# A change to a kernel

A Trainium2 kernel in Tile for eight cores. Each change is traced through the code before it is run; then its result is given, and at the end why.

## The reference

~~~python
import numpy as np
import jax
import jax.numpy as jnp
def _softmax(x, axis=-1):
    return jax.nn.softmax(x, axis=axis)
def _gelu(x):
    return jax.nn.gelu(x, approximate=True)
def _silu(x):
    return jax.nn.silu(x)
def _sigmoid(x):
    return jax.nn.sigmoid(x)
def _layernorm(x, axis=-1, eps=1e-05):
    m = jnp.mean(x, axis=axis, keepdims=True)
    v = jnp.var(x, axis=axis, keepdims=True)
    return (x - m) / jnp.sqrt(v + eps)
def _scatter_add(tgt, idx, src, axis=0):
    return tgt.at[idx].add(src)
def _segment_sum(src, seg, n):
    return jax.ops.segment_sum(src, seg, n)
kernel_name = 'mk_seq_preln_d1_jaxref_r8_2a67a3'
def setup_float32(seed: int=0):
    np.random.seed(seed)
    _w = jnp.asarray
    def _L0_attn_setup():
        import jax, jax.numpy as jnp
        import numpy as np
        EMBED_DIM = 128
        NUM_HEADS = 16
        HEAD_DIM = EMBED_DIM // NUM_HEADS
        NUM_DECAYS = 2
        BATCH = 2
        SEQ = 256
        W_SCALE = 0.02
        key = jax.random.key(0)
        ks = jax.random.split(key, 12)
        d = EMBED_DIM
        inp = {'x': jax.random.normal(ks[0], (BATCH, SEQ, d), dtype=jnp.float32), 'Wq': jax.random.normal(ks[1], (d, d), dtype=jnp.float32) * W_SCALE, 'bq': jnp.zeros((d,), dtype=jnp.float32), 'Wk': jax.random.normal(ks[2], (d, d), dtype=jnp.float32) * W_SCALE, 'bk': jnp.zeros((d,), dtype=jnp.float32), 'Wv': jax.random.normal(ks[3], (d, d), dtype=jnp.float32) * W_SCALE, 'bv': jnp.zeros((d,), dtype=jnp.float32), 'Wo': jax.random.normal(ks[4], (d, d), dtype=jnp.float32) * W_SCALE, 'bo': jnp.zeros((d,), dtype=jnp.float32), 'decay_params': jax.random.uniform(ks[5], (NUM_HEADS, NUM_DECAYS), dtype=jnp.float32), 'mix_weights': jax.random.normal(ks[6], (NUM_HEADS, NUM_DECAYS), dtype=jnp.float32)}
        return inp
    _L0_attn_in = _L0_attn_setup()
    def _L0_ffn_setup():
        import jax, jax.numpy as jnp
        import numpy as np
        TOP_P = 0.8
        B, T, H, F, E = (2, 256, 128, 512, 8)
        key = jax.random.key(0)
        k0, k1, k2, k3 = jax.random.split(key, 4)
        x = jax.random.normal(k0, (B, T, H), jnp.float32)
        Wr = jax.random.normal(k1, (H, E), jnp.float32) * 0.02
        br = jnp.zeros((E,), jnp.float32)
        W1 = jax.random.normal(k2, (E, H, F), jnp.float32) * 0.02
        b1 = jnp.zeros((E, F), jnp.float32)
        W2 = jax.random.normal(k3, (E, F, H), jnp.float32) * 0.02
        b2 = jnp.zeros((E, H), jnp.float32)
        return {'x': x, 'Wr': Wr, 'br': br, 'W1': W1, 'b1': b1, 'W2': W2, 'b2': b2}
    _L0_ffn_in = _L0_ffn_setup()
    _d = {'L0_attn_x': _L0_attn_in['x'], 'L0_attn_Wq': _L0_attn_in['Wq'], 'L0_attn_bq': _L0_attn_in['bq'], 'L0_attn_Wk': _L0_attn_in['Wk'], 'L0_attn_bk': _L0_attn_in['bk'], 'L0_attn_Wv': _L0_attn_in['Wv'], 'L0_attn_bv': _L0_attn_in['bv'], 'L0_attn_Wo': _L0_attn_in['Wo'], 'L0_attn_bo': _L0_attn_in['bo'], 'L0_attn_decay_params': _L0_attn_in['decay_params'], 'L0_attn_mix_weights': _L0_attn_in['mix_weights'], 'L0_ffn_Wr': _L0_ffn_in['Wr'], 'L0_ffn_br': _L0_ffn_in['br'], 'L0_ffn_W1': _L0_ffn_in['W1'], 'L0_ffn_b1': _L0_ffn_in['b1'], 'L0_ffn_W2': _L0_ffn_in['W2'], 'L0_ffn_b2': _L0_ffn_in['b2']}
    _x0 = _d['L0_attn_x']
    _d['L0_attn_x'] = jax.random.normal(jax.random.fold_in(jax.random.key(0), 1), (1, 2048, 128), dtype=_x0.dtype)
    del _x0
    return _d
def reference_float32(L0_attn_x, L0_attn_Wq, L0_attn_bq, L0_attn_Wk, L0_attn_bk, L0_attn_Wv, L0_attn_bv, L0_attn_Wo, L0_attn_bo, L0_attn_decay_params, L0_attn_mix_weights, L0_ffn_Wr, L0_ffn_br, L0_ffn_W1, L0_ffn_b1, L0_ffn_W2, L0_ffn_b2):
    def _L0_attn_ref(x, Wq, bq, Wk, bk, Wv, bv, Wo, bo, decay_params, mix_weights):
        import jax, jax.numpy as jnp
        import numpy as np
        EMBED_DIM = 128
        NUM_HEADS = 16
        HEAD_DIM = EMBED_DIM // NUM_HEADS
        NUM_DECAYS = 2
        BATCH = 2
        SEQ = 256
        W_SCALE = 0.02
        B, S, _ = x.shape
        H, D = (NUM_HEADS, HEAD_DIM)
        def proj(W, b):
            return (jnp.einsum('bse,fe->bsf', x, W) + b).reshape(B, S, H, D).transpose(0, 2, 1, 3)
        q = proj(Wq, bq)
        k = proj(Wk, bk)
        v = proj(Wv, bv)
        attn_scores = jnp.einsum('bhqd,bhkd->bhqk', q, k) / jnp.sqrt(jnp.float32(D))
        t = jnp.arange(S, dtype=jnp.float32)
        time_diffs = jnp.abs(t[:, None] - t[None, :])
        dp = jnp.clip(decay_params, 0.01, 0.9999)
        decay_masks = dp[:, :, None, None] ** time_diffs[None, None, :, :]
        mix = jax.nn.softmax(mix_weights, axis=-1)
        decay_mask = jnp.einsum('hnqk,hn->hqk', decay_masks, mix)
        attn_scores = attn_scores * decay_mask[None]
        attn_probs = jax.nn.softmax(attn_scores, axis=-1)
        out = jnp.einsum('bhqk,bhkd->bhqd', attn_probs, v)
        out = out.transpose(0, 2, 1, 3).reshape(B, S, H * D)
        return jnp.einsum('bse,fe->bsf', out, Wo) + bo
    def _L0_ffn_ref(x, Wr, br, W1, b1, W2, b2):
        import jax, jax.numpy as jnp
        import numpy as np
        TOP_P = 0.8
        B, T, H, F, E = (2, 256, 128, 512, 8)
        probs = jax.nn.softmax(x @ Wr + br, axis=-1)
        sorted_idx = jnp.argsort(-probs, axis=-1)
        sorted_probs = jnp.take_along_axis(probs, sorted_idx, axis=-1)
        cum = jnp.cumsum(sorted_probs, axis=-1)
        mask = cum < TOP_P
        mask = mask.at[..., 0].set(True)
        inv = jnp.argsort(sorted_idx, axis=-1)
        keep = jnp.take_along_axis(mask, inv, axis=-1)
        gate = probs * keep
        h = jax.nn.relu(jnp.einsum('bth,ehf->betf', x, W1) + b1[None, :, None, :])
        y = jnp.einsum('betf,efh->beth', h, W2) + b2[None, :, None, :]
        return jnp.einsum('bte,beth->bth', gate, y)
    x = L0_attn_x
    x = x + _L0_attn_ref(_layernorm(x, axis=-1), L0_attn_Wq, L0_attn_bq, L0_attn_Wk, L0_attn_bk, L0_attn_Wv, L0_attn_bv, L0_attn_Wo, L0_attn_bo, L0_attn_decay_params, L0_attn_mix_weights)
    x = x + _L0_ffn_ref(_layernorm(x, axis=-1), L0_ffn_Wr, L0_ffn_br, L0_ffn_W1, L0_ffn_b1, L0_ffn_W2, L0_ffn_b2)
    return x
_drawn_inputs = setup_float32
def setup_float32(seed=0):
    import zlib
    import numpy as np
    out = dict(_drawn_inputs(seed))
    spreads = {'L0_attn_bq': (0.0, 0.8),
     'L0_attn_bk': (0.0, 0.8),
     'L0_attn_bv': (0.0, 0.378),
     'L0_attn_bo': (0.0, 0.1),
     'L0_ffn_br': (0.0, 0.389),
     'L0_ffn_b1': (0.0, 0.8),
     'L0_ffn_b2': (0.0, 0.268)}
    factors = {'L0_attn_Wq': 8.0,
     'L0_attn_Wk': 8.0,
     'L0_attn_Wv': 8.0,
     'L0_attn_decay_params': 8.0,
     'L0_attn_mix_weights': 8.0,
     'L0_ffn_W1': 2.807}
    for name, (base, spread) in spreads.items():
        noise = np.random.default_rng([zlib.crc32(name.encode()), seed]).standard_normal(out[name].shape)
        drawn = base * np.exp(spread * noise) if base else spread * noise
        out[name] = jnp.asarray(drawn.astype(out[name].dtype))
    for name, factor in factors.items():
        out[name] = (out[name] * factor).astype(out[name].dtype)
    return out
def setup_inputs():
    return {k: jnp.asarray(v).astype(jnp.bfloat16) for k, v in setup_float32(0).items()}
def reference(**inputs):
    out = reference_float32(**{k: v.astype(jnp.float32) for k, v in inputs.items()})
    return jax.tree.map(lambda v: v.astype(jnp.bfloat16), out)
~~~

## The kernel

This version passes the check below. Parts that the changes do not touch are left out, as marked.

~~~python
import numpy as np
import ml_dtypes
import concourse.bass as bass
from concourse import mybir
from concourse.bass_isa import ReduceOp
DT = mybir.dt
BF = DT.bfloat16
F32 = DT.float32
ALU = mybir.AluOpType
AF = mybir.ActivationFunctionType
AX = mybir.AxisListType
ET = mybir.EngineType
PSUM = bass.MemoryType.PSUM
S, E, H, D, NX, FF = 2048, 128, 16, 8, 8, 512
P = 128
RS8 = float(1.0 / np.sqrt(8.0))
JUNK = 0
LO, HI = 1e-27, 1e36
SHIFT = -40.0
def input_shard_spec():
    return {}
def _head(T, g, hh):
    return 2 * (4 * T + g) + hh
def _constants():
    perm = np.zeros((P, 2, P), np.float32)
    hs = np.zeros((32, 2, 2, P), np.float32)
# ... lines 27 to 58 left out
def kernel(tc, ins, outs):
# ... lines 60 to 67 left out
    mscr = nc.dram_tensor("mscr", [H, 256], BF, kind="Internal")
    with (
        tc.sbuf_pool(name="c", bufs=1) as cp,
        tc.sbuf_pool(name="w", bufs=2) as wp,
        tc.sbuf_pool(name="pp", bufs=8) as pp,
        tc.tile_pool(name="ps_s", bufs=3, space=PSUM) as pss,
        tc.tile_pool(name="ps_a", bufs=1, space=PSUM) as psa,
        tc.tile_pool(name="ps_m", bufs=1, space=PSUM) as psm,
    ):
        _body(tc, nc, ins, x, out, hsd, c1d, seld, etd, mscr, cp, wp, pp, pss, psa, psm)
def _body(tc, nc, ins, x, out, hsd, c1d, seld, etd, mscr, cp, wp, pp, pss, psa, psm):
    nvec, nact, npe, npool, nsp = nc.vector, nc.scalar, nc.tensor, nc.gpsimd, nc.sync
    WARM = 0
    def ps_tile(shape, dt=F32, name="pm", warm=0):
        warm = warm and WARM
        if not warm:
            return psm.tile(shape, dt, name=name, tag="pm")
        t = psm.tile([P, 512], F32, name=name, tag="pm")
        keep_warm(t, warm)
        n = int(np.prod(shape[1:]))
        v = t[: shape[0], 0:n]
        if len(shape) == 3:
            v = v.rearrange("p (a b) -> p a b", a=shape[1])
        return v
    def keep_warm(t, k, n=512):
        for _ in range(k):
            npe.matmul(t[:, 0:n], junk[:, 0:P], junk[:, 0:n], start=True, stop=True)
    def sp_tile(name="sp"):
        return pss.tile([P, 2, 512], F32, name=name, tag="sp")
    pro = tc.manual_schedule(engines={ET.PE, ET.Activation, ET.DVE})
    pro.__enter__()
    junk = cp.tile([P, 512], BF, name="junk")
    nvec.memset(junk[:], 0.0)
    spid = nsp.partition_id()
    vpid = nvec.partition_id()
    side = [nvec.snap(((vpid + r) & 8) >> 3) for r in range(8)]
    xr = [cp.tile([P, 2, E], BF, name=f"x{r}") for r in range(8)]
    def load_x(r):
        b = nsp.snap(((spid + r) & 7) * 256) if r else nsp.snap(spid * 256)
        nsp.dma_start(out=xr[r][:], in_=x[bass.ds(b, 256), :].rearrange("(t p) e -> p t e", p=P))
    NC1 = c1d.shape[1]
    c1 = cp.tile([P, NC1], BF, name="c1")
    dpm = cp.tile([32, 2], BF, name="dpm")
    hs = cp.tile([32, 4, P], BF, name="hs_sel")
    brb = cp.tile([P, 2], BF, name="brb")
    et = cp.tile([P, 8], F32, name="et")
    wnat = cp.tile([P, 4, E], BF, name="wnat")
    bcol = cp.tile([P, 1], BF, name="bcol")
    nact.dma_start(out=c1[:], in_=c1d[:, :])
    nact.dma_start(out=hs[:], in_=hsd[:, :].rearrange("p (a b) -> p a b", a=4))
    nact.dma_start(out=dpm[:, 0:1], in_=ins["L0_attn_decay_params"].rearrange("h n -> (h n)").unsqueeze(1))
    nact.dma_start(out=dpm[:, 1:2], in_=ins["L0_attn_mix_weights"].rearrange("h n -> (h n)").unsqueeze(1))
    nact.preload_act_table_set("natural_log_exp_and_others")
    load_x(0)
    npool.dma_start(out=wnat[:, 1, :], in_=ins["L0_attn_Wq"][:, :])
    npool.dma_start(out=wnat[:, 0, :], in_=ins["L0_attn_Wk"][:, :])
    load_x(1)
    npool.dma_start(out=brb[:, 1:2], in_=ins["L0_attn_bk"][:].unsqueeze(1))
    npool.dma_start(out=brb[:, 0:1], in_=ins["L0_attn_bq"][:].unsqueeze(1))
    load_x(2)
    nsp.dma_start(out=wnat[:, 2, :], in_=ins["L0_attn_Wv"][:, :])
    nsp.dma_start(out=et[:], in_=etd[bass.ds(spid, 1), :].to_broadcast([P, 8]))
    for r in range(3, 8):
        load_x(r)
    nsp.dma_start(out=wnat[:, 3, :], in_=ins["L0_attn_Wo"][:, :])
    nsp.dma_start(out=bcol[:, 0:1], in_=ins["L0_attn_bv"][:].unsqueeze(1))
    sel = cp.tile([P, 2, 2, P], BF, name="sel")
    w1 = cp.tile([P, NX, FF], BF, name="w1")
    w2 = cp.tile([P, NX, 4, E], BF, name="w2")
    wr = cp.tile([P, NX], BF, name="wr")
    brow = cp.tile([1, E + NX], BF, name="brow")
    b1n = cp.tile([32, P], BF, name="b1n")
    b2n = cp.tile([NX, E], BF, name="b2n")
    nsp.dma_start(out=sel[:], in_=seld[:, :].rearrange("p (a b c) -> p a b c", a=2, b=2))
    nsp.dma_start(out=brow[:, 0:E], in_=ins["L0_attn_bo"][:].unsqueeze(0))
    nsp.dma_start(out=brow[:, E : E + NX], in_=ins["L0_ffn_br"][:].unsqueeze(0))
    nsp.dma_start(out=b1n[:], in_=ins["L0_ffn_b1"].rearrange("e (c p) -> (e c) p", p=P))
    nsp.dma_start(out=b2n[:], in_=ins["L0_ffn_b2"][:, :])
    nsp.dma_start(out=wr[:], in_=ins["L0_ffn_Wr"][:, :])
    nsp.dma_start(out=w1[:], in_=ins["L0_ffn_W1"].rearrange("e h f -> h e f"))
    nsp.dma_start(out=w2[:], in_=ins["L0_ffn_W2"].rearrange("e (c p) h -> p e c h", p=P))
    o = 0
    def cslice(n):
        nonlocal o
        r = c1[:, o : o + n]
        o += n
        return r
    ident = cslice(P)
    c_perm = cslice(2 * P)
# ... lines 157 to 159 left out
    eps = cp.tile([P, 1], F32, name="eps")
    nvec.memset(eps[:], 1e-5)
    mhalf = cp.tile([P, 2], F32, name="mhalf")
    nvec.memset(mhalf[:], -0.5)
    onesc = cp.tile([P, 1], BF, name="onesc")
    nvec.memset(onesc[:], 1.0)
    ones1 = cp.tile([1, P], BF, name="ones1")
    nvec.memset(ones1[:], 1.0)
    it = cp.tile([P, 2, 258], F32, name="it")
    npool.iota(it[:, 0, :], pattern=[[1, 258]], base=0, channel_multiplier=0, allow_small_or_imprecise_dtypes=True)
    npool.iota(it[:, 1, :], pattern=[[-1, 258]], base=257, channel_multiplier=0, allow_small_or_imprecise_dtypes=True)
    def ln_stats(nt, tiles, tag, act=False):
        st = wp.tile([P, nt, 6], F32, name="bst", tag="bst" + tag, bufs=4)
        mv = wp.tile([P, nt, 2], F32, name="bmv", tag="bmv" + tag, bufs=4)
        rs = wp.tile([P, nt], F32, name="rs", tag="rs" + tag, bufs=4)
        for i, t in enumerate(tiles):
            nvec.bn_stats(out=st[:, i, :], in_=t)
        for i in range(nt):
            nvec.bn_aggr(out=mv[:, i, :], in_=st[:, i, :])
        if act:
            nact.activation(rs[:], mv[:, :, 1], AF.Ln, bias=eps[:])
            nact.activation(rs[:], rs[:], AF.Exp, scale=-0.5)
        else:
            npool.tensor_scalar(out=rs[:], in0=mv[:, :, 1], scalar1=1e-5, scalar2=None, op0=ALU.add)
            npool.tensor_tensor(out=rs[:], in0=rs[:], in1=mhalf[:, 0:nt], op=ALU.pow)
        return mv, rs
    XN, XT, KT, VT = {}, {}, {}, {}
    pos1, pos2 = {}, {}
    def at(d, n, f):
        d.setdefault(n, []).append(f)
    HALF = {3: 1, 4: 2, 5: 3}
    def prep_ln(r, fast):
        MV[r] = ln_stats(2, [xr[r][:, i, :] for i in range(2)], "1", act=fast)
        prep_norm(r, npool, (0,) if r in HALF else (0, 1))
        if r in HALF:
            at(pos2, HALF[r], lambda: prep_norm(r, nvec, (1,)))
    MV = {}
    def prep_norm(r, eng, part=(0, 1)):
        mv, rs = MV[r]
        xn = XN[r] if r in XN else wp.tile([P, 2, E], BF, name="xn", bufs=4)
        for i in part:
            eng.tensor_scalar(
                out=xn[:, i, :], in0=xr[r][:, i, :], scalar1=mv[:, i, 0:1], scalar2=rs[:, i : i + 1],
                op0=ALU.subtract, op1=ALU.mult,
            )
        XN[r] = xn
    def prep_xt(*rs, act=False):
        xT = cp.tile([P, 256 * len(rs)], BF, name=f"xT{rs[0]}")
        pt = ps_tile([P, 2 * len(rs), P], BF)
        for j, r in enumerate(rs):
            for i in range(2):
                npe.transpose(pt[:, 2 * j + i, :], XN[r][:, i, :], ident)
            XT[r] = xT[:, 256 * j : 256 * j + 256]
        if act:
            nact.activation(xT[:], pt[:], AF.Copy)
        else:
            nvec.tensor_copy(xT[:], pt[:])
    def prep_k(r, between=None):
        kt = cp.tile([P, 2, 256], BF, name=f"kt{r}")
        ps = ps_tile([P, 2, 256], warm=1)
# ... lines 220 to 229 left out
    def prep_v(r, pool=None):
        vt = cp.tile([P, 4, NX, 32], BF, name=f"vt{r}")
        npool.memset(vt[:, :, :, 16:32], 1.0)
        ps = psa.tile([P, 4, P], F32, name="v0", tag="acc") if pool else ps_tile([P, 4, P])
        for i in range(4):
            npe.matmul(ps[:, i, :], XT[r + i // 2][:, i % 2 * P : i % 2 * P + P], wvT[:], start=True, stop=True)
        nvec.tensor_copy(vt[:, :, :, 0:16], ps[:, :, :].rearrange("p t (a b) -> p t a b", a=8))
        VT[r], VT[r + 1] = vt[:, 0:2], vt[:, 2:4]
    wkT = cp.tile([P, 2, P], BF, name="wkT")
    wqT = cp.tile([P, 2, P], BF, name="wqT")
    wvT = cp.tile([P, P], BF, name="wvT")
    dpc = cp.tile([P, 2], F32, name="dpc")
    lnp = cp.tile([P, 2], F32, name="lnp")
    tab = cp.tile([P, 2, 2, 258], BF, name="tab")
    mx = cp.tile([P, 2], F32, name="mx")
    md = cp.tile([P, 2, 2], F32, name="md")
    me = cp.tile([P, 2, 2], F32, name="me")
    msum = cp.tile([P, 2], F32, name="msum")
    mix = cp.tile([P, 2], F32, name="mix")
    mixs = cp.tile([P, 2], F32, name="mixs")
    brw = cp.tile([P, 2, 2], F32, name="brw")
    hm = cp.tile([P, 2], F32, name="hm")
    sc = cp.tile([P, 2, 8], F32, name="sc")
    ksp = cp.tile([P, 2, 2, P], BF, name="ksp")
    q0m = cp.tile([P, 2, 256], BF, name="q0m")
    qsp = cp.tile([P, 2, 2, 2, P], BF, name="qsp")
    def special_k(ch):
        ko = P if ch == 0 else 0
        tb = tab[:, :, 0, 1:129] if ch == 0 else tab[:, :, 1, 129:257]
        nvec.tensor_tensor(out=ksp[:, ch, :, :], in0=kown[:, :, ko : ko + P], in1=tb, op=ALU.mult)
    def special_q(ch):
        t = wp.tile([P, 2, P], BF, name="qst")
        tb = tab[:, :, 1, 130:258] if ch == 0 else tab[:, :, 0, 0:128]
        nvec.tensor_tensor(out=t[:], in0=q0m[:, :, ch * P : ch * P + P], in1=tb, op=ALU.mult)
        for hh in range(2):
            nvec.tensor_scalar(
                out=qsp[:, ch, :, hh, :], in0=t[:], scalar1=hm[:, hh : hh + 1], scalar2=None, op0=ALU.mult
            )
    wt = psa.tile([P, 512], F32, name="wt", tag="acc")
# ... lines 269 to 278 left out
    dv = cp.tile([P, 2, 2, 2], F32, name="dv")
    nvec.tensor_copy(dv[:], dvp[:])
    nvec.tensor_scalar(out=dpc[:], in0=dv[:, :, 0, 0], scalar1=0.01, scalar2=0.9999, op0=ALU.max, op1=ALU.min)
    nvec.tensor_tensor(out=mx[:], in0=dv[:, :, 0, 1], in1=dv[:, :, 1, 1], op=ALU.max)
    nvec.tensor_tensor(out=md[:], in0=dv[:, :, :, 1], in1=mx[:].unsqueeze(2).to_broadcast([P, 2, 2]), op=ALU.subtract)
# ... lines 284 to 291 left out
    nvec.tensor_tensor(out=msum[:], in0=me[:, :, 0], in1=me[:, :, 1], op=ALU.add)
# ... lines 293 to 297 left out
    nvec.tensor_tensor(out=mix[:], in0=me[:, :, 0], in1=msum[:], op=ALU.mult)
    nvec.tensor_scalar(out=mixs[:], in0=mix[:], scalar1=RS8, scalar2=None, op0=ALU.mult)
# ... lines 300 to 303 left out
    qk, k0p, q1p = sp_tile("qk"), sp_tile("k0p"), psa.tile([P, 512], F32, name="q1p", tag="acc")
    kown = cp.tile([P, 2, 256], BF, name="kown")
# ... lines 306 to 318 left out
    nvec.tensor_scalar(out=kown[:, 0, :], in0=k0p[:, 0, 0:256], scalar1=brw[:, 1, 0:1], scalar2=None, op0=ALU.add)
# ... lines 320 to 325 left out
    qT = cp.tile([P, 2, 2, 2, 2, P], BF, name="qT")
    qd = cp.tile([P, 2, 2, 2, P], BF, name="qd")
    def q_sides(ch, bb=None):
        qs = wp.tile([P, 2, 2, P], BF, name="qs")
        for sd in range(2):
            o2 = ch * P + (2 if sd == 0 else 0)
            nvec.tensor_tensor(
                out=qs[:, sd, :, :], in0=q0m[:, :, ch * P : ch * P + P], in1=tab[:, :, 1 - sd, o2 : o2 + P], op=ALU.mult
            )
        for hh in range(2):
            nvec.tensor_scalar(
                out=qT[:, ch, :, :, hh, :], in0=qs[:], scalar1=hm[:, hh : hh + 1], scalar2=None, op0=ALU.mult
            )
    def q_diag(ch):
        for hh in range(2):
            nvec.tensor_scalar(
                out=qd[:, ch, :, hh, :], in0=q0m[:, :, ch * P : ch * P + P], scalar1=hm[:, hh : hh + 1],
                scalar2=None, op0=ALU.mult,
            )
    QS = {}
    def make_q(ch, r):
        t = wp.tile([P, 2, 2, P], BF, name="qsel", tag="qsel", bufs=5)
        for T in range(2):
            nvec.tensor_scalar(
                out=t[:, T, :, :], in0=qT[:, ch, bass.ds(side[r], 1), T, :, :].rearrange("p o b c -> p (o b) c"),
                scalar1=sc[:, T, r : r + 1], scalar2=None, op0=ALU.mult,
            )
        QS[ch, r] = t
    dmsk = cp.tile([P, H, P], BF, name="dmsk")
    hd = cp.tile([P, 2, H], BF, name="hd")
    def diag_mask0():
        for T in range(2):
            nvec.tensor_scalar(
                out=hd[:, T, :], in0=c_hd0[:, T * H : T * H + H], scalar1=mix[:, T : T + 1], scalar2=None, op0=ALU.mult
            )
    def diag_mask1():
        ps = ps_tile([H, P])
        for T in range(2):
            npe.matmul(ps[:], hd[:, T, :], tab[:, T, 0, 0:P], start=(T == 0), stop=(T == 1))
        mext = cp.tile([H, 256], BF, name="mext")
        nvec.tensor_copy(mext[:, 127:255], ps[:])
        nvec.tensor_copy(mext[:, 0:127], ps[:, 127:0:-1])
        nvec.memset(mext[:, 255:256], 0.0)
        nsp.dma_start(out=mscr[:, :], in_=mext[:])
        nsp.dma_start(out=dmsk[:], in_=bass.AP(mscr, 0, [[1, P], [256, H], [1, P]]))
    woT = cp.tile([P, P], BF, name="woT")
    woP = cp.tile([P, 2, 2, E], BF, name="woP")
    bvb = cp.tile([P, P], BF, name="bvb")
    b1T = cp.tile([P, 32], F32, name="b1T")
    def wo_a():
        ps = ps_tile([P, P])
        npe.matmul(ps[:], wnat[:, 3, :], ident[:], start=True, stop=True)
        nvec.tensor_copy(woT[:], ps[:])
        npool.tensor_copy(bvb[:], bcol[:, 0:1].to_broadcast([P, P]))
    def wo_b():
        ps = ps_tile([P, 2, 2, E])
        for T in range(2):
            for hh in range(2):
                npe.matmul(ps[:, T, hh, :], sel[:, T, hh, :], woT[:], start=True, stop=True)
        nvec.tensor_copy(woP[:], ps[:])
    nb1 = cp.tile([P, 32], F32, name="nb1")
    b1m = cp.tile([P, NX, 4, NX], BF, name="b1m")
    b2h = cp.tile([NX, E], F32, name="b2h")
    b2hb = cp.tile([NX, E], BF, name="b2hb")
    def b1_t():
        ps = ps_tile([P, 32], BF)
        npe.transpose(ps[:], b1n[:], ident[0:32, 0:32])
        nvec.tensor_copy(b1T[:], ps[:])
        nvec.tensor_scalar(out=nb1[:], in0=b1T[:], scalar1=-1.0, scalar2=None, op0=ALU.mult)
        nvec.tensor_tensor(
            out=b1m[:], in0=b1T[:].rearrange("p (e c) -> p e c", e=NX).unsqueeze(3).to_broadcast([P, NX, 4, NX]),
            in1=c_id8.rearrange("p (e k) -> p e k", e=NX).unsqueeze(2).to_broadcast([P, NX, 4, NX]), op=ALU.mult,
        )
    def b2_a(part):
        ps = ps_tile([NX, E])
        e = 2 * part + 1
        for c in range(4):
            npe.matmul(ps[:], b1m[:, e, c, :], w2[:, e, c, :], start=(c == 0), stop=(c == 3))
        nvec.tensor_tensor(out=(b2hb if part == 3 else b2h)[:], in0=ps[:], in1=(b2h if part else b2n)[:], op=ALU.add)
    SP, PT = {}, {}
    accs = {}
    def operands(ch, kb):
        r, kk = kb // 2, kb % 2
        if r:
            return KT[r][:, :, kk * P : kk * P + P], QS[ch, r]
        if kb == ch:
            return kown[:, :, kk * P : kk * P + P], qd[:, ch, :, :, :]
        return ksp[:, ch, :, :], qsp[:, ch, :, :, :]
    def emit_s(ch, kb, halves=(0, 1), warm=0):
        kt, qv = operands(ch, kb)
        for half in halves:
            sp = SP[ch, kb, half] = sp_tile()
            if warm and half == halves[0]:
                keep_warm(sp[:, 0, :], 1, warm)
        for T in range(2):
            for half in halves:
                for g in (2 * half, 2 * half + 1):
                    sl = slice(32 * g, 32 * g + 32)
                    npe.matmul(
                        SP[ch, kb, half][:, g % 2, T * 256 : T * 256 + 256], kt[sl, T, :], qv[sl, T, :, :],
                        start=True, stop=True,
                    )
        if kb == ch:
            for half in halves:
                emit_mask(ch, kb, half)
    SM = {}
    def emit_mask(ch, kb, half):
        sp = SP[ch, kb, half]
        sm = wp.tile([P, 2, 2, 2, P], F32, name="sm")
        for gg in range(2):
            g = 2 * half + gg
            mk = dmsk[:].rearrange("p (t g h) i -> p t g h i", t=2, g=4)[:, :, g, :, ::-1]
            nvec.tensor_tensor(
                out=sm[:, gg, :, :, :], in0=sp[:, gg, :].rearrange("p (t h q) -> p t h q", t=2, h=2), in1=mk, op=ALU.mult
            )
        SM[ch, half] = sm
    def emit_e(ch, kb, held=None):
        res = []
        for half in range(2):
            sp = SP[ch, kb, half]
            pt = (cp if held else pp).tile([P, 2, 2, 2, P], BF, name=f"pth{half}{held}" if held else "pt")
            if kb == ch:
                nact.activation(pt[:], SM[ch, half][:], AF.Exp, bias=SHIFT)
            else:
                nact.activation(pt[:].rearrange("p a b c d -> p a (b c d)"), sp[:], AF.Exp, bias=SHIFT)
            res.append(pt)
        PT[ch, kb] = res
    def emit_pv(ch, kb, first, last):
        r, kk = kb // 2, kb % 2
        if first:
            acc_t = psa.tile([P, 512], F32, name="acc")
            accs[ch] = acc_t
        acc = accs[ch]
        for T in range(2):
            for g in range(4):
                npe.matmul(
                    acc[32 * g : 32 * g + 32, T * 256 : T * 256 + 256], VT[r][:, kk, 4 * T + g, :],
                    PT[ch, kb][g // 2][:, g % 2, T, :, :],
                    start=(first and T == 0), stop=last, skip_group_check=True,
                )
    res = cp.tile([P, 2, E], BF, name="res")
    st8 = {}
    def mid_a(ch):
        acc = accs[ch]
        tsp = wp.tile([P, 16, 32], F32, name="tsp")
        rc = wp.tile([P, 16], F32, name="rc")
        rsh = wp.tile([P, 16, 32], F32, name="rsh")
        osb = wp.tile([P, 512], BF, name="osb")
        nvec.transpose(tsp[:].rearrange("p a b -> p (a b)"), acc[:])
        st8["tsp", ch] = tsp
        nvec.reciprocal(rc[:], tsp[:, :, 16])
        nvec.transpose(rsh[:].rearrange("p a b -> p (a b)"), rc[:].unsqueeze(2).to_broadcast([P, 16, 32]))
        nvec.tensor_tensor(out=osb[:], in0=acc[:], in1=rsh[:].rearrange("p a b -> p (a b)"), op=ALU.mult)
        st8["osb", ch] = osb
    okc = cp.tile([P, 2, 2, 16], BF, name="okc")
    flag = cp.tile([1, 2], DT.int32, name="flag")
    def guard_a(ch):
        t = st8["tsp", ch]
        npool.tensor_scalar(out=okc[:, ch, 0, :], in0=t[:, :, 16], scalar1=LO, scalar2=None, op0=ALU.is_gt)
        npool.tensor_scalar(out=okc[:, ch, 1, :], in0=t[:, :, 16], scalar1=HI, scalar2=None, op0=ALU.is_lt)
    def guard_b():
        ps = ps_tile([1, 64])
        npe.matmul(ps[:], onesc[:], okc[:].rearrange("p a b c -> p (a b c)"), start=True, stop=True)
        cnt = wp.tile([1, 1], F32, name="cnt")
        nvec.tensor_reduce(out=cnt[:], in_=ps[:], axis=AX.X, op=ALU.add)
        nvec.tensor_copy(flag[:, 0:1], cnt[:])
    def mid_b(ch):
        osb = st8["osb", ch]
        ps = ps_tile([P, E])
        npe.matmul(ps[:], ones1[:], brow[:, 0:E], start=True, stop=False)
        npe.matmul(ps[:], bvb[:], woT[:], start=False, stop=False)
        for i in range(4):
            npe.matmul(ps[:], osb[:, i * P : i * P + P], woP[:, i // 2, i % 2, :], start=False, stop=(i == 3))
        x1 = wp.tile([P, E], F32, name="x1")
        nvec.tensor_tensor(out=x1[:], in0=ps[:], in1=xr[0][:, ch, :], op=ALU.add)
        st8["x1", ch] = x1
    def mid_b2(ch):
        st8["ln", ch] = ln_stats(1, [st8["x1", ch][:]], "2", act=(ch == 1))
    def mid_b3(ch):
        mv, rs = st8["ln", ch]
        xn2 = wp.tile([P, E], BF, name="xn2")
        nvec.tensor_scalar(
            out=xn2[:], in0=st8["x1", ch][:], scalar1=mv[:, 0, 0:1], scalar2=rs[:, 0:1], op0=ALU.subtract, op1=ALU.mult
        )
        st8["xn2", ch] = xn2
    def mid_c(ch):
        pt = ps_tile([P, P], BF)
        npe.transpose(pt[:], st8["xn2", ch][:], ident)
        xT = wp.tile([P, P], BF, name="xT2")
        nvec.tensor_copy(xT[:], pt[:])
        st8["xT", ch] = xT
    def router_a(ch):
        xT = st8["xT", ch]
        ps = ps_tile([P, NX])
        npe.matmul(ps[:], ones1[:], brow[:, E : E + NX], start=True, stop=False)
        npe.matmul(ps[:], xT[:], wr[:], start=False, stop=True)
        sc4 = wp.tile([P, 4], F32, name="rsc")
        pr = wp.tile([P, NX], F32, name="pr")
        nvec.tensor_reduce(out=sc4[:, 0:1], in_=ps[:], axis=AX.X, op=ALU.max)
        nvec.tensor_scalar(out=sc4[:, 1:2], in0=sc4[:, 0:1], scalar1=-1.0, scalar2=None, op0=ALU.mult)
        st8["rt", ch] = (ps, sc4, pr)
    def router_a2(ch):
        ps, sc4, pr = st8["rt", ch]
        nact.activation(pr[:], ps[:], AF.Exp, bias=sc4[:, 1:2], accum_out=sc4[:, 2:3])
    def router_steps(ch):
        ps, sc4, pr = st8["rt", ch]
        pj = pr[:].unsqueeze(1).to_broadcast([P, NX, NX])
        pe = pr[:].unsqueeze(2).to_broadcast([P, NX, NX])
        ge = wp.tile([P, NX, NX], F32, name="ge")
        gt = wp.tile([P, NX, NX], F32, name="gt")
        cr = wp.tile([P, 2, NX], F32, name="cr")
        gate = wp.tile([P, NX], F32, name="gate")
        gb = wp.tile([P, NX], BF, name="gateb")
        st8["gate", ch], st8["gb", ch] = gate, gb
        yield nvec.tensor_tensor(out=ge[:], in0=pj, in1=pe, op=ALU.is_ge)
        yield nvec.tensor_tensor(out=gt[:], in0=pj, in1=pe, op=ALU.is_gt)
        yield nvec.tensor_tensor(out=ge[:], in0=ge[:], in1=c_le.rearrange("p (a b) -> p a b", a=NX), op=ALU.mult)
        yield nvec.reciprocal(sc4[:, 3:4], sc4[:, 2:3])
        yield nvec.tensor_tensor(out=ge[:], in0=ge[:], in1=gt[:], op=ALU.max)
        yield nvec.tensor_scalar(out=sc4[:, 2:3], in0=sc4[:, 2:3], scalar1=0.8, scalar2=None, op0=ALU.mult)
        yield nvec.tensor_tensor(out=gt[:], in0=ge[:], in1=pj, op=ALU.mult)
        yield nvec.tensor_reduce(out=cr[:, 0, :], in_=gt[:], axis=AX.X, op=ALU.add)
        yield nvec.tensor_tensor(out=cr[:, 1, :], in0=cr[:, 0, :], in1=pr[:], op=ALU.is_le)
        yield nvec.scalar_tensor_tensor(
            out=cr[:, 0, :], in0=cr[:, 0, :], scalar=sc4[:, 2:3], in1=cr[:, 1, :], op0=ALU.is_lt, op1=ALU.max
        )
        yield nvec.scalar_tensor_tensor(
            out=gate[:], in0=pr[:], scalar=sc4[:, 3:4], in1=cr[:, 0, :], op0=ALU.mult, op1=ALU.mult
        )
        yield nvec.tensor_copy(gb[:], gate[:])
    def router_b(ch):
        pt = ps_tile([NX, P], BF)
        npe.transpose(pt[:], st8["gb", ch][:], ident)
        gT = wp.tile([NX, P], BF, name="gT")
        nvec.tensor_copy(gT[:], pt[:])
        st8["gT", ch] = gT
    def router_c(ch):
        x1 = st8["x1", ch]
        ps = ps_tile([P, E])
        npe.matmul(ps[:], st8["gT", ch][:], b2hb[:], start=True, stop=True)
        nvec.tensor_tensor(out=x1[:], in0=ps[:], in1=x1[:], op=ALU.add)
    def ffn_h(ch, e, ps):
        xT = st8["xT", ch]
        for c in range(4):
            npe.matmul(ps[:, c * P : c * P + P], w1[:, e, c * P : c * P + P], xT[:], start=True, stop=True)
        st8["hp", ch, e] = ps
    def ffn_r(ch, e, act):
        ps = st8["hp", ch, e]
        hs = wp.tile([P, 4, P], BF, name="hs", tag="hs", bufs=8)
        if act:
            for c in range(4):
                i = e * 4 + c
                nact.activation(hs[:, c, :], ps[:, c * P : c * P + P], AF.Relu, bias=b1T[:, i : i + 1])
        else:
            nvec.tensor_tensor(
                out=hs[:], in0=ps[:, 0:512].rearrange("p (c t) -> p c t", c=4),
                in1=nb1[:, 4 * e : 4 * e + 4].unsqueeze(2).to_broadcast([P, 4, P]), op=ALU.max,
            )
        st8["hs", ch, e] = hs
    def ffn_y(ch, e, ps):
        hs = st8["hs", ch, e]
        for c in range(4):
            npe.matmul(ps[:], hs[:, c, :], w2[:, e, c, :], start=(c == 0), stop=(c == 3))
        st8["yp", ch, e] = ps
    def ffn_acc(ch, e, last):
        x1, gate = st8["x1", ch], st8["gate", ch]
        dst = res[:, ch, :] if last else x1[:]
        nvec.scalar_tensor_tensor(
            out=dst, in0=st8["yp", ch, e][:], scalar=gate[:, e : e + 1], in1=x1[:], op0=ALU.mult, op1=ALU.add
        )
    slots = [(0, 1), (1, 0)] + [(0, kb) for kb in range(2, 12)] + [(0, 0), (0, 12), (0, 13), (0, 14), (1, 1), (0, 15)]
    slots += [(1, kb) for kb in range(2, 16)]
    N = len(slots)
    at(pos1, 0, lambda: prep_k(1, lambda: q_sides(0)))
    at(pos1, 0, lambda: make_q(0, 1))
    at(pos1, 1, lambda: prep_xt(2))
    at(pos2, 1, lambda: prep_k(2))
    at(pos2, 1, lambda: make_q(0, 2))
    at(pos1, 2, lambda: prep_v(0, psa))
    at(pos1, 3, lambda: prep_xt(3))
    at(pos2, 3, lambda: prep_k(3))
    at(pos1, 4, lambda: prep_v(2))
    at(pos2, 4, lambda: prep_xt(4, 5))
    at(pos2, 5, lambda: prep_k(4))
    at(pos2, 6, lambda: prep_v(4))
    at(pos2, 7, lambda: prep_k(5))
    at(pos2, 8, lambda: prep_xt(6, 7))
    at(pos1, 10, lambda: prep_k(6))
    at(pos1, 11, lambda: prep_v(6))
    at(pos2, 12, lambda: prep_k(7))
    for r, n in ((3, 0), (4, 1), (5, 2), (6, 4), (7, 5)):
        at(pos2, n, lambda r=r: prep_ln(r, False))
    for r, n in ((3, 3), (4, 5), (5, 7), (6, 9), (7, 12)):
        at(pos2, n, lambda r=r: make_q(0, r))
    at(pos2, 4, diag_mask0)
    at(pos1, 5, diag_mask1)
    at(pos2, 6, lambda: q_diag(0))
    at(pos2, 8, lambda: q_sides(1))
    at(pos2, 10, lambda: q_diag(1))
    at(pos1, 14, b1_t)
    at(pos1, 16, wo_a)
    at(pos1, 17, wo_b)
    for i, (d, n) in enumerate(((pos1, 15), (pos1, 18), (pos2, 24), (pos2, 26))):
        at(d, n, lambda i=i: b2_a(i))
    for r in range(1, 8):
        n = slots.index((1, 2 * r)) - 4
        at(pos2, n, lambda r=r: make_q(1, r))
    at(pos2, 18, lambda: mid_a(0))
    at(pos2, 19, lambda: guard_a(0))
    at(pos1, 20, lambda: mid_b(0))
    at(pos2, 20, lambda: mid_b2(0))
    at(pos2, 21, lambda: mid_b3(0))
    at(pos1, 22, lambda: mid_c(0))
    at(pos2, 22, lambda: router_a(0))
    at(pos2, 23, lambda: router_a2(0))
    rsA = []
    at(pos2, 23, lambda: (rsA.append(router_steps(0)), [next(rsA[0]) for _ in range(6)]))
    at(pos1, 24, lambda: list(rsA[0]))
    for i, e in enumerate((1, 3, 5, 7)):
        at(pos1, 23 + 2 * i, lambda e=e: (ffn_h(0, e, ps_tile([P, 512])), ffn_r(0, e, False)))
        at(pos1, 24 + 2 * i, lambda e=e: (ffn_y(0, e, ps_tile([P, E])), ffn_acc(0, e, False)))
    at(pos2, 28, lambda: router_b(0))
    at(pos2, 30, lambda: router_c(0))
    pvs = {n + 1: [n] for n in range(N)}
    pvs[1], pvs[2], pvs[3] = [], [], [0, 2]
    pvs[17] = []
    pvs[19], pvs[20], pvs[21], pvs[22], pvs[23] = [], [1], [16, 18], [19, 20], [21, 22]
    order = [n for k in sorted(pvs) for n in pvs[k]]
    firsts = [next(n for n in order if slots[n][0] == ch) for ch in range(2)]
    lasts = [[n for n in order if slots[n][0] == ch][-1] for ch in range(2)]
    emit_s(*slots[0])
    prep_ln(2, False)
    special_k(1)
    special_q(1)
    prep_xt(1)
    for n in range(N + 1):
        if n + 1 < N:
            if slots[n + 1][0] == slots[n + 1][1]:
                emit_s(*slots[n + 1], (1,))
            else:
                emit_s(*slots[n + 1], warm=JUNK)
        for f in pos1.get(n, ()):
            f()
        if n < N:
            emit_e(*slots[n], held=f"_{n}" if n in (1, 16) else None)
        for m in pvs.get(n, ()):
            emit_pv(*slots[m], m in firsts, m in lasts)
        if n + 2 < N and slots[n + 2][0] == slots[n + 2][1]:
            emit_s(*slots[n + 2], (0,), warm=JUNK)
        for f in pos2.get(n, ()):
            f()
    hp = {}
    def pair(j, ch=1, es=None):
        es = es or (2 * j, 2 * j + 1)
        hp[j] = sp_tile("hp")
        for i in range(2):
            ffn_h(ch, es[i], hp[j][:, i, :])
        for e in es:
            if e % 2 == 0:
                ffn_r(ch, e, True)
    def ytile():
        return psa.tile([P, E], F32, name="yacc", tag="acc")
    pair(4, 0, (0, 2))
    pair(5, 0, (4, 6))
    mid_a(1)
    guard_a(1)
    yA = sp_tile("yA")
    ffn_y(0, 0, yA[:, 0, 0:E])
    mid_b(1)
    ffn_y(0, 2, yA[:, 1, 0:E])
    mid_b2(1)
    ffn_acc(0, 0, False)
    ffn_acc(0, 2, False)
    mid_b3(1)
    yB = sp_tile("yB")
    ffn_y(0, 4, yB[:, 0, 0:E])
    mid_c(1)
    router_a(1)
    ffn_y(0, 6, yB[:, 1, 0:E])
    router_a2(1)
    ffn_acc(0, 4, False)
    ffn_acc(0, 6, True)
    rs_ = router_steps(1)
    def y(e):
        ffn_y(1, e, ps_tile([P, E]) if e % 2 else ytile())
    pair(0)
    pair(1)
    ffn_r(1, 1, False)
    for _ in range(7):
        next(rs_)
    pair(2)
    ffn_r(1, 3, False)
    for _ in rs_:
        pass
    guard_b()
    router_b(1)
    y(0)
    ffn_r(1, 5, False)
    ffn_acc(1, 0, False)
    router_c(1)
    pair(3)
    y(1)
    ffn_acc(1, 1, False)
    y(2)
    ffn_acc(1, 2, False)
    ffn_r(1, 7, False)
    for e in range(3, NX):
        y(e)
        ffn_acc(1, e, e == NX - 1)
    pro.__exit__(None, None, None)
    def shifted():
        for ch in range(2):
            top = [wp.tile([P, 2, 512], F32, name=f"top{half}", tag=f"top{half}", bufs=1) for half in range(2)]
            for kb in range(16):
                if kb >= 2 and kb % 2 == 0:
                    make_q(ch, kb // 2)
                emit_s(ch, kb)
                for half in range(2):
                    v = top[half][:]
                    new = SM[ch, half][:].rearrange("p g t h q -> p g (t h q)") if kb == ch else SP[ch, kb, half][:]
                    if kb == 0:
                        nvec.tensor_copy(v, new)
                    else:
                        nvec.tensor_tensor(out=v, in0=new, in1=v, op=ALU.max)
            for half in range(2):
                v = top[half][:].rearrange("p g f -> p (g f)")
                npool.partition_all_reduce(v, v, P, ReduceOp.max)
            for kb in range(16):
                if kb >= 2 and kb % 2 == 0:
                    make_q(ch, kb // 2)
                emit_s(ch, kb)
                pts = []
                for half in range(2):
                    new = SM[ch, half][:].rearrange("p g t h q -> p g (t h q)") if kb == ch else SP[ch, kb, half][:]
                    d = wp.tile([P, 2, 512], F32, name="shf", tag="shf")
                    nvec.tensor_tensor(out=d[:], in0=new, in1=top[half][:], op=ALU.subtract)
                    pt = pp.tile([P, 2, 2, 2, P], BF, name="pt")
                    nact.activation(pt[:].rearrange("p a b c d -> p a (b c d)"), d[:], AF.Exp)
                    pts.append(pt)
                PT[ch, kb] = pts
                emit_pv(ch, kb, kb == 0, kb == 15)
            for f in (mid_a, mid_b, mid_b2, mid_b3, mid_c, router_a, router_a2):
                f(ch)
            for _ in router_steps(ch):
                pass
            router_b(ch)
            router_c(ch)
            for e in range(NX):
                hp = sp_tile("hp")
                ffn_h(ch, e, hp[:, 0, :])
                ffn_r(ch, e, e % 2 == 0)
                ffn_y(ch, e, ps_tile([P, E]))
                ffn_acc(ch, e, e == NX - 1)
    ok = nc.values_load(flag[0:1, 0:1], min_val=0, max_val=64 * P)
    with tc.If(ok < 64 * P, preferred_fallthrough_block=False):
        shifted()
    every = cp.tile([P, 8, 2, E], BF, name="every")
# ... lines 783 to 789 left out
    ov = out.rearrange("(r a p) f -> p r a f", r=8, a=2)
    nsp.dma_start(out=ov[:, 0:4], in_=every[:, 0:4])
    nact.dma_start(out=ov[:, 4:8], in_=every[:, 4:8])
~~~

## The check

Each version is built for the chip and then run in the instruction-level simulator with its race detector on. The run must end, and the outputs must be finite and agree with the reference within bounds. A version can fail by a data race, a semaphore race, a deadlock, NaN or inf, wrong values, a read of memory that it has not written, or a refusal by the build. The simulator fills memory that was never written with NaN and refuses most reads of bytes that still belong to an earlier tile. Tile gives a tile its slot at its first write; tiles of one tag take their slots in the order in which the code first writes them, while other ready work may be reordered; a deadlock over slots is found when the kernel is built. The race detector takes semaphore waits and drains, with what follows from them, as order. Queue order serves between TensorE's matmuls and transposes, except in the row-tile case below; on another engine it does not order a compute instruction's write after an earlier compute instruction's read, whatever the distance. It also counts as data races, when nothing orders them, two engines on one PSUM bank and 32-partition quadrant, reads included; two matmuls from different row tiles of one tiling mode into one bank and quadrant; and two Pool instructions in which different Q7 cores both read or both write the same 16 partitions, the cores being counted from each operand's start partition. A wait on an engine's compute instruction covers its earlier compute instructions. Most reads of SBUF or PSUM bytes last written under another tensor's name are refused, padding included.

## Change 1, to the kernel above

~~~diff
--- before.py
+++ after.py
@@ -138,12 +138,14 @@
     brow = cp.tile([1, E + NX], BF, name="brow")
     b1n = cp.tile([32, P], BF, name="b1n")
     b2n = cp.tile([NX, E], BF, name="b2n")
+    b1row = cp.tile([1, NX * FF], BF, name="b1row")
     nsp.dma_start(out=sel[:], in_=seld[:, :].rearrange("p (a b c) -> p a b c", a=2, b=2))
     nsp.dma_start(out=brow[:, 0:E], in_=ins["L0_attn_bo"][:].unsqueeze(0))
     nsp.dma_start(out=brow[:, E : E + NX], in_=ins["L0_ffn_br"][:].unsqueeze(0))
     nsp.dma_start(out=b1n[:], in_=ins["L0_ffn_b1"].rearrange("e (c p) -> (e c) p", p=P))
     nsp.dma_start(out=b2n[:], in_=ins["L0_ffn_b2"][:, :])
     nsp.dma_start(out=wr[:], in_=ins["L0_ffn_Wr"][:, :])
+    nsp.dma_start(out=b1row[:], in_=ins["L0_ffn_b1"].rearrange("e f -> (e f)").unsqueeze(0))
     nsp.dma_start(out=w1[:], in_=ins["L0_ffn_W1"].rearrange("e h f -> h e f"))
     nsp.dma_start(out=w2[:], in_=ins["L0_ffn_W2"].rearrange("e (c p) h -> p e c h", p=P))
     o = 0
@@ -464,18 +466,21 @@
                     start=(first and T == 0), stop=last, skip_group_check=True,
                 )
     res = cp.tile([P, 2, E], BF, name="res")
+    tsn = cp.tile([P, 16, 32], BF, name="tsn")
+    npool.memset(tsn[:], 0.0)
     st8 = {}
     def mid_a(ch):
         acc = accs[ch]
         tsp = wp.tile([P, 16, 32], F32, name="tsp")
         rc = wp.tile([P, 16], F32, name="rc")
-        rsh = wp.tile([P, 16, 32], F32, name="rsh")
         osb = wp.tile([P, 512], BF, name="osb")
         nvec.transpose(tsp[:].rearrange("p a b -> p (a b)"), acc[:])
         st8["tsp", ch] = tsp
         nvec.reciprocal(rc[:], tsp[:, :, 16])
-        nvec.transpose(rsh[:].rearrange("p a b -> p (a b)"), rc[:].unsqueeze(2).to_broadcast([P, 16, 32]))
-        nvec.tensor_tensor(out=osb[:], in0=acc[:], in1=rsh[:].rearrange("p a b -> p (a b)"), op=ALU.mult)
+        nvec.tensor_tensor(
+            out=tsn[:, :, 0:16], in0=tsp[:, :, 0:16], in1=rc[:].unsqueeze(2).to_broadcast([P, 16, 16]), op=ALU.mult
+        )
+        nvec.transpose(osb[:], tsn[:].rearrange("p a b -> p (a b)"))
         st8["osb", ch] = osb
     okc = cp.tile([P, 2, 2, 16], BF, name="okc")
     flag = cp.tile([1, 2], DT.int32, name="flag")
@@ -562,24 +567,33 @@
     def router_c(ch):
         x1 = st8["x1", ch]
         ps = ps_tile([P, E])
-        npe.matmul(ps[:], st8["gT", ch][:], b2hb[:], start=True, stop=True)
+        npe.matmul(ps[:], st8["gT", ch][:], (b2n if ch else b2hb)[:], start=True, stop=True)
         nvec.tensor_tensor(out=x1[:], in0=ps[:], in1=x1[:], op=ALU.add)
-    def ffn_h(ch, e, ps):
+    def ffn_bias(e, ps):
+        for c in range(4):
+            i = e * FF + c * P
+            npe.matmul(
+                ps[:, c * P : c * P + P], b1row[:, i : i + P], ones1[:], start=True, stop=False, skip_group_check=True
+            )
+    def ffn_h(ch, e, ps, biased=False):
         xT = st8["xT", ch]
         for c in range(4):
-            npe.matmul(ps[:, c * P : c * P + P], w1[:, e, c * P : c * P + P], xT[:], start=True, stop=True)
+            npe.matmul(
+                ps[:, c * P : c * P + P], w1[:, e, c * P : c * P + P], xT[:], start=not biased, stop=True,
+                skip_group_check=biased,
+            )
         st8["hp", ch, e] = ps
-    def ffn_r(ch, e, act):
+    def ffn_r(ch, e, eng):
         ps = st8["hp", ch, e]
         hs = wp.tile([P, 4, P], BF, name="hs", tag="hs", bufs=8)
-        if act:
-            for c in range(4):
-                i = e * 4 + c
-                nact.activation(hs[:, c, :], ps[:, c * P : c * P + P], AF.Relu, bias=b1T[:, i : i + 1])
+        pv = ps[:, 0:512].rearrange("p (c t) -> p c t", c=4)
+        if eng == "act":
+            nact.activation(hs[:], pv, AF.Relu)
+        elif eng == "dve":
+            nvec.tensor_scalar(out=hs[:], in0=pv, scalar1=0.0, scalar2=None, op0=ALU.max)
         else:
             nvec.tensor_tensor(
-                out=hs[:], in0=ps[:, 0:512].rearrange("p (c t) -> p c t", c=4),
-                in1=nb1[:, 4 * e : 4 * e + 4].unsqueeze(2).to_broadcast([P, 4, P]), op=ALU.max,
+                out=hs[:], in0=pv, in1=nb1[:, 4 * e : 4 * e + 4].unsqueeze(2).to_broadcast([P, 4, P]), op=ALU.max
             )
         st8["hs", ch, e] = hs
     def ffn_y(ch, e, ps):
@@ -642,7 +656,7 @@
     at(pos2, 23, lambda: (rsA.append(router_steps(0)), [next(rsA[0]) for _ in range(6)]))
     at(pos1, 24, lambda: list(rsA[0]))
     for i, e in enumerate((1, 3, 5, 7)):
-        at(pos1, 23 + 2 * i, lambda e=e: (ffn_h(0, e, ps_tile([P, 512])), ffn_r(0, e, False)))
+        at(pos1, 23 + 2 * i, lambda e=e: (ffn_h(0, e, ps_tile([P, 512])), ffn_r(0, e, "max")))
         at(pos1, 24 + 2 * i, lambda e=e: (ffn_y(0, e, ps_tile([P, E])), ffn_acc(0, e, False)))
     at(pos2, 28, lambda: router_b(0))
     at(pos2, 30, lambda: router_c(0))
@@ -674,64 +688,70 @@
             emit_s(*slots[n + 2], (0,), warm=JUNK)
         for f in pos2.get(n, ()):
             f()
-    hp = {}
-    def pair(j, ch=1, es=None):
-        es = es or (2 * j, 2 * j + 1)
-        hp[j] = sp_tile("hp")
-        for i in range(2):
-            ffn_h(ch, es[i], hp[j][:, i, :])
-        for e in es:
-            if e % 2 == 0:
-                ffn_r(ch, e, True)
-    def ytile():
-        return psa.tile([P, E], F32, name="yacc", tag="acc")
-    pair(4, 0, (0, 2))
-    pair(5, 0, (4, 6))
+    def prefill(es):
+        t = sp_tile("hp")
+        for i, e in enumerate(es):
+            ffn_bias(e, t[:, i, :])
+        return t
+    hA = [prefill((0, 2)), prefill((4, 6))]
+    for i, e in enumerate((0, 2, 4, 6)):
+        ffn_h(0, e, hA[i // 2][:, i % 2, :], True)
+        ffn_r(0, e, "act")
     mid_a(1)
     guard_a(1)
     yA = sp_tile("yA")
     ffn_y(0, 0, yA[:, 0, 0:E])
+    ffn_y(0, 2, yA[:, 1, 0:E])
     mid_b(1)
-    ffn_y(0, 2, yA[:, 1, 0:E])
+    yB = sp_tile("yB")
+    ffn_y(0, 4, yB[:, 0, 0:E])
+    ffn_y(0, 6, yB[:, 1, 0:E])
     mid_b2(1)
+    guard_b()
     ffn_acc(0, 0, False)
     ffn_acc(0, 2, False)
+    hB = {}
+    def prefillB(*es):
+        t = prefill(es)
+        for i, e in enumerate(es):
+            hB[e] = t[:, i, :]
+    prefillB(0, 1)
     mid_b3(1)
-    yB = sp_tile("yB")
-    ffn_y(0, 4, yB[:, 0, 0:E])
+    prefillB(5, 6)
+    ffn_acc(0, 4, False)
     mid_c(1)
     router_a(1)
-    ffn_y(0, 6, yB[:, 1, 0:E])
     router_a2(1)
-    ffn_acc(0, 4, False)
+    for e in (0, 1):
+        ffn_h(1, e, hB[e], True)
+        ffn_r(1, e, "act")
+    ffn_h(1, 5, hB[5], True)
+    ffn_r(1, 5, "dve")
     ffn_acc(0, 6, True)
-    rs_ = router_steps(1)
-    def y(e):
-        ffn_y(1, e, ps_tile([P, E]) if e % 2 else ytile())
-    pair(0)
-    pair(1)
-    ffn_r(1, 1, False)
-    for _ in range(7):
-        next(rs_)
-    pair(2)
-    ffn_r(1, 3, False)
-    for _ in rs_:
+    ffn_h(1, 6, hB[6], True)
+    prefillB(2, 3)
+    for e in (2, 3):
+        ffn_h(1, e, hB[e], True)
+        ffn_r(1, e, "act")
+    for _ in router_steps(1):
         pass
-    guard_b()
+    ffn_r(1, 6, "dve")
     router_b(1)
-    y(0)
-    ffn_r(1, 5, False)
-    ffn_acc(1, 0, False)
+    prefillB(4)
+    ffn_h(1, 4, hB[4], True)
+    ffn_r(1, 4, "act")
+    prefillB(7)
+    ffn_h(1, 7, hB[7], True)
+    def y(e, i, last=False):
+        ffn_y(1, e, ps_tile([P, E]) if i % 2 else psa.tile([P, E], F32, name="yacc", tag="acc"))
+        ffn_acc(1, e, last)
+    y(0, 0)
+    y(5, 1)
+    ffn_r(1, 7, "dve")
+    y(1, 0)
     router_c(1)
-    pair(3)
-    y(1)
-    ffn_acc(1, 1, False)
-    y(2)
-    ffn_acc(1, 2, False)
-    ffn_r(1, 7, False)
-    for e in range(3, NX):
-        y(e)
-        ffn_acc(1, e, e == NX - 1)
+    for i, e in enumerate((2, 6, 3, 4, 7)):
+        y(e, i, e == 7)
     pro.__exit__(None, None, None)
     def shifted():
         for ch in range(2):
@@ -772,8 +792,11 @@
             router_c(ch)
             for e in range(NX):
                 hp = sp_tile("hp")
-                ffn_h(ch, e, hp[:, 0, :])
-                ffn_r(ch, e, e % 2 == 0)
+                relu = ch == 1 or e % 2 == 0
+                if relu:
+                    ffn_bias(e, hp[:, 0, :])
+                ffn_h(ch, e, hp[:, 0, :], relu)
+                ffn_r(ch, e, "act" if relu else "max")
                 ffn_y(ch, e, ps_tile([P, E]))
                 ffn_acc(ch, e, e == NX - 1)
     ok = nc.values_load(flag[0:1, 0:1], min_val=0, max_val=64 * P)
~~~

### Trace

1. The hunks in order.
 - New `b1row` [1, 4096] bf16 in pool `cp`, filled by one SP DMA.
 - New `tsn` [P,16,32] bf16 in `cp`, zeroed by Pool. `rsh` is gone from `mid_a`; the normalization now happens in the transposed layout and one bf16 transpose follows.
 - `router_c` uses `b2n` for chunk 1 and `b2hb` for chunk 0.
 - New `ffn_bias`: four K=1 matmuls into one PSUM bank. `ffn_h` gains `biased`; `ffn_r` gains modes "act", "dve" and "max".
 - The tail is reordered: tag "sp" (3 slots of two banks), "pm" and "acc" (one each), with `guard_b` earlier.
 - `shifted` uses the same helpers.

2. `b1row`: does it hold the bytes under its own name before the first read? `nsp.dma_start(out=b1row[:], in_=ins["L0_ffn_b1"].rearrange("e f -> (e f)").unsqueeze(0))` writes 4096 elements, and index `i = e * FF + c * P` peaks at 7*512+384 = 3968, slice end 4096. In bounds. Both operands, `b1row[:, i : i + P]` and `ones1[:]`, sit on partition 0 with K=1, so each product is out[m, n] = b1[e, 128c+m] for all tokens n. That is the right layout, since `ffn_h` puts features on partitions. Tile makes the matmul wait for the DMA.

3. `mid_a`: is the new normalization the same arithmetic? `tsp` holds 32x32 block transposes of `acc`; column 16 is the denominator, as `rc` takes it. `tsn[:, :, 0:16]` = `tsp[:, :, 0:16]` times `rc` broadcast over 16. The bf16 transpose of [P,512] restores the blocks into `osb`. Columns 16 to 31 of `tsn` come from `npool.memset(tsn[:], 0.0)`, so nothing unwritten is read. Rows 16 to 31 of each block used to be about 1 and are now 0. Their weight in `woP` comes from `sel`, whose contents are partly left out (`_constants`), while `vt[:, :, :, 0:16]` shows that the values live in the first 16 rows. `tsn` has one buffer shared by chunks 0 and 1, but its readers and writers after the memset are all DVE, and Tile orders the later write behind the earlier read.

4. `router_c`: which correction is due? "max" gives max(h, -b1) = relu(h + b1) - b1, so it needs the b1·W2 term, and `b2_a` adds it for odd experts e = 2*part+1. Chunk 0 still uses "max" for 1, 3, 5, 7 and keeps `b2hb`. Chunk 1 uses plain relu for all eight, so `b2n` is due, provided that the PSUM input to relu already contains b1. That condition passes to the next step.

5. Does `ffn_bias` leave b1 in PSUM for `ffn_h` to add to? One expert owns `t[:, i, :]`, 512 fp32 = 2 KiB, exactly one bank, all 128 partitions. The lines are `npe.matmul(ps[:, c * P : c * P + P], ..., start=True, stop=False, skip_group_check=True)` for c = 0..3, then `ffn_h` with `start=not biased`, so False.
 The Trainium skill, on the PSUM page, says that a matmul with `first_mm` clears the has_written bits of the whole 2 KiB bank over the quadrants it writes, not only of its own columns, and leaves the data alone. By hand for expert 0:
 - bias c=0: all 512 bits cleared, columns 0-127 written with b1, their bits set.
 - bias c=1: all 512 bits cleared again, including 0-127; columns 128-255 written and set.
 - bias c=2: all cleared; columns 256-383 set.
 - bias c=3: all cleared; columns 384-511 set.
 State on leaving: the b1 data is in all four column blocks, but only 384-511 carry set bits.
 Then `ffn_h`, no start:
 - c=0: bits clear on 0-127, so W1·x overwrites b1.
 - c=1 and c=2: the same, b1 lost.
 - c=3: bits set, W1·x is added to b1. Correct.
 Three quarters of the hidden features lose b1.

6. Could `start` reach only its own columns here? `emit_pv` answers it: `start=(first and T == 0)` with T=1 writing columns 256-511 unstarted. That is correct only if the T=0 start also cleared the bits of columns 256-511 in the quadrant, so those are overwritten rather than added to stale contents. The same rule holds in both places. `skip_group_check=True` removes a group check but not the bit behaviour.

7. How large is the loss? The bias spread is 0.8 (`'L0_ffn_b1': (0.0, 0.8)`). W1 is 0.02 * 2.807 per element over 128 normalized inputs, about 0.64 per feature, so the lost term exceeds the signal. It affects chunk 0 experts 0, 2, 4, 6 and all eight chunk 1 experts, on every core, whatever the schedule. No other term makes up for it: `b2hb` corrects odd experts only and `b2n` not at all. The values stay finite, because the overwriting writes real products.

8. Slots of "sp" in the tail: is there a cycle? Order of first writes: hA(0,2), hA(4,6), yA, yB, B(0,1), B(5,6), B(2,3), B(4), B(7). If the three slots go in turn:
 - yB needs hA(0,2) read; its two ACT relus are issued earlier.
 - B(0,1) needs hA(4,6) read; likewise.
 - B(5,6) needs yA read; `ffn_acc(0, 0)` and `(0, 2)` precede it in code, and their PE inputs do too.
 - B(2,3) needs yB read; `ffn_acc(0, 6, True)` stands before it, and the DVE work ahead of that, `ffn_r(1, 5, "dve")`, needs only the earlier `ffn_h(1, 5, ...)`.
 - B(4) needs ACT on 0 and 1, B(7) needs DVE on 5 and 6, all issued before.
 Every wait points backwards, so no cycle appears.

9. "pm", "acc" and `hs`. `guard_b` takes "pm" after `mid_b(1)` has been evacuated into `x1`, and `okc` for both chunks is written by the `guard_a` calls already issued. "acc" is freed by the first transpose in `mid_a(1)`, before the `yacc` tiles. `hs` has 8 buffers: chunk 1's eight replace chunk 0's odd then even ones, whose `ffn_y` reads are issued earlier on PE. None of these waits on later work.

10. Operands and engines. `nact.activation(hs[:], pv, AF.Relu)` reads one bank and writes SBUF; `nvec.tensor_scalar` with max 0 takes one PSUM input. Both are legal. The DVE read of `hB[5]` and the PE writes to `hB[6]` use different banks of one tile, so they do not collide. Space grows by 8192 + 1024 bytes less two `rsh` buffers of 2048, about 5 KiB; the whole total cannot be formed.

11. Weighing. Storage, slot order, engines and the attention rewrite close. The bias prefill does not: each started matmul clears the bits of the three blocks beside it, and the unstarted ones then overwrite b1 in three blocks of four. This happens on every run, raises no error by itself and yields finite numbers. The forecast is an output that disagrees with the reference.

Verdict before the run: it gives wrong values (chance of passing: 4 in 100).

### Result

The version gave wrong values.

~~~text
AssertionError: relative error 7.289973e-02 > 2e-2
assert 0.07289972746607663 < 0.02
~~~

## Trying a fix

Step 5 found it: the relative error of 0.0729 against 2e-2 is likely b1 lost in three column blocks of four, through `start=True` on every `ffn_bias` matmul. The repair needs one start per bank, on `c == 0`, since `ffn_h` with `start=False` must find all 512 columns' bits set.

~~~diff
--- before.py
+++ after.py
@@ -574,5 +574,5 @@
             i = e * FF + c * P
             npe.matmul(
-                ps[:, c * P : c * P + P], b1row[:, i : i + P], ones1[:], start=True, stop=False, skip_group_check=True
+                ps[:, c * P : c * P + P], b1row[:, i : i + P], ones1[:], start=(c == 0), stop=False, skip_group_check=True
             )
     def ffn_h(ch, e, ps, biased=False):
~~~

Block 0 clears the bank; blocks 1 to 3 find clear bits, overwrite stale data and set their own bits. All four `ffn_h` matmuls then add to b1, which `b2n` and the relu modes expect. No bytes, slots or waits are added. The new risk is reliance on block 0 going first, as in `emit_pv`, also inside `shifted`. A second value fault in the left-out `sel` contents is possible but unlikely. Chance of passing: 90 in 100.

The patched version passed the check.

The run bears out the cause: with this line alone changed, the values agree, so the `tsn` rewrite and the forecast's doubt about `sel` show no fault under the check. The patch cures the fault and gives up nothing of the change; `shifted` calls the same `ffn_bias`, so no other place needs mending, though the result does not show whether that arm ran. The patched version was not run on a chip.

## Why change 1 failed

The rule that decides is the one on the Trainium skill's PSUM page: a started matmul clears the written-bits of its whole bank in the quadrants it writes. Before the change every `ffn_h` matmul started and stopped on its own columns, and b1 came in on the read, so no later matmul needed those bits. The page measured the clearing on trn2: a chip would give wrong sums too, without an error.

The trace in hindsight. The forecast was right, by the real cause. Step 5 decided it by walking the bits of one bank through four started bias matmuls and four unstarted ones; step 6 rightly drew the same bank-wide rule from `start=(first and T == 0)` in `emit_pv`. Recounted: slice end 4096, feature spread about 0.64, `rsh` buffers of 2048 bytes, net growth 5120 bytes, and the backward waits of step 8, if the three "sp" slots go in turn, all hold. Step 3 leaned on `sel`, whose contents in `_constants` are left out, and step 10 left the space total open. The failing version was built and ran as far as the comparison, which settles the space; the patched version keeps the `tsn` rewrite and passed, which settles step 3 within the check's bounds. No second fault showed.

To carry over. When a bias or other seed is put into PSUM by several matmuls that share one bank and quadrant, and later matmuls add to it, walk the written-bits per column block. Each block's seed must start, find its bits clear or add onto zeros, and no other matmul with `start=True` in that bank and quadrant may come between a block's seed and the last matmul that adds to that block. Where all blocks are seeded before any is added to, as here, this leaves at most one start, on the first seed.
